# A change to a kernel

A Trainium2 kernel in raw Bass. Each change is traced through the code before it is run; then its result is given, and at the end why.

## The inputs

The reference program's inputs, by name, type and shape:

~~~text
L0_attn_a_x: float32 [32, 256, 128]
L0_attn_a_Wq: float32 [128, 128]
L0_attn_a_Wk: float32 [128, 128]
L0_attn_a_Wq2: float32 [128, 128]
L0_attn_a_Wk2: float32 [128, 128]
L0_attn_a_Wv: float32 [128, 128]
L0_attn_a_Wproj: float32 [128, 128]
L0_attn_b_W_charge: float32 [1, 128]
L0_attn_b_b_charge: float32 [1]
L0_attn_b_W_shell: float32 [64, 128]
L0_attn_b_b_shell: float32 [64]
L0_attn_b_omega: float32 [32, 64]
L0_attn_b_rff_bias: float32 [32]
L0_attn_b_W_combine: float32 [64, 320]
L0_attn_b_W_v: float32 [128, 128]
L0_attn_b_b_v: float32 [128]
L0_attn_b_W_out: float32 [128, 128]
L0_attn_b_b_out: float32 [128]
L0_attn_b_log_temp: float32 []
L0_ffn_centroids: float32 [8, 128]
L0_ffn_ln_g: float32 [128]
L0_ffn_ln_b: float32 [128]
L0_ffn_w1: float32 [8, 128, 512]
L0_ffn_b1: float32 [8, 512]
L0_ffn_w2: float32 [8, 512, 128]
L0_ffn_b2: float32 [8, 128]
~~~

## The kernel

This version passes the check below. Parts that the changes do not touch are left out, as marked.

~~~python
import math
from contextlib import ExitStack
import concourse.bass as bass
from concourse import mybir
F32 = mybir.dt.float32
BF16 = mybir.dt.bfloat16
I32 = mybir.dt.int32
U32 = mybir.dt.uint32
U16 = mybir.dt.uint16
ALU = mybir.AluOpType
ACT = mybir.ActivationFunctionType
AX = mybir.AxisListType
# ... lines 13 to 20 left out
E = 8
CAP = TOKENS // E
F = 512
FC = F // P
SLOTS = CAP // P
# ... lines 26 to 38 left out
def wait_apart(eng, semaphore, value, passed):
    eng.wait_ge(semaphore, value)
    eng.sem_inc(passed, 1)
class Chain:
    def __init__(self, eng, sem):
        self.eng, self.sem, self.n = eng, sem, 0
    def __call__(self, ins):
        self.n += 1
        ins.then_inc(self.sem, 1)
        self.eng.wait_ge(self.sem, self.n)
def phase(nc, body, *args):
    used = []
    def sem(name):
        used.append(nc.alloc_semaphore(name))
# ... lines 53 to 56 left out
def build(nc, d):
    with ExitStack() as whole:
        def keep(name, shape, dt=F32):
            return whole.enter_context(nc.sbuf_tensor(name, shape, dt))
        k = {
# ... lines 62 to 66 left out
            "high_key": keep("high_key", [P, E, TILES], U16),
            "low_key": keep("low_key", [P, E, TILES], U16),
# ... lines 69 to 71 left out
            "cent": keep("cent", [P, E]),
# ... lines 73 to 76 left out
            "place": keep("place", [P, 2 * SLOTS, TILES], BF16),
            "eighth": keep("eighth", [P, 2 * SLOTS, TILES], BF16),
# ... lines 79 to 92 left out
            "b_consts": nc.alloc_semaphore("attention_b_consts"),
            "consts": nc.alloc_semaphore("expert_consts"),
            "norm_consts": nc.alloc_semaphore("norm_consts"),
# ... lines 96 to 193 left out
def attention_a(nc, sem, d, k):
# ... lines 195 to 198 left out
    GROUPS = [(0, 1, 0), (1, 1, 0), (0, 1, 1), (1, 1, 1), (0, 0, 0), (0, 0, 1)]
    LAG = 3
    DIAGONAL = [n for n, (keys, queries, half) in enumerate(GROUPS) if keys == queries]
    MASKS = len(DIAGONAL)
    ROOMS = 3
    with ExitStack() as ctx:
# ... lines 205 to 254 left out
        def plan(eng, turn):
            turn(0, 0, 3)
            with eng.Fori(0, (B - 4) // 2) as i:
# ... lines 258 to 264 left out
        def later(g):
            return not isinstance(g, int) or g > 0
        with nc.Block() as block:
# ... lines 268 to 277 left out
            def _(pool):
# ... lines 279 to 281 left out
                def add(g, t):
                    pool.wait_ge(terms_done, 3 * (PER * g + t + 1))
                    if later(g):
# ... lines 285 to 295 left out
                def turn(g, par, more):
                    if more:
                        add(g + 1, 1)
                    for n in DIAGONAL:
                        mask(g, n)
                    if more >= 2:
                        add(g + 2, 0)
                plan(pool, turn)
            @block.scalar
            def _(act):
                def normalise(g):
                    if later(g):
# ... lines 308 to 312 left out
                def copy_xt(g):
                    act.wait_ge(xt_done, g + 1)
                    if later(g):
# ... lines 316 to 332 left out
                def copy_first(g, n):
                    for b in range(2):
                        unit = 2 * (STEPS * g + n) + b
                        act.wait_ge(first_done, unit + 1)
                        if later(g) or n >= 2:
                            act.wait_ge(patt_done, unit - 3)
                        act.activation(first[n % 2][:, b, :], p_first[b][:], ACT.Identity).then_inc(first_copied, 1)
                def copy_z(g):
                    act.wait_ge(z_done, STEPS * (g + 1))
                    if later(g):
# ... lines 343 to 354 left out
                def turn(g, par, more):
                    copy_first(g, 0)
                    copy_first(g, 1)
                    if later(g):
                        copy_z(g - 1)
                    copy_first(g, 2)
                    if more:
                        spread_queries(g + 1, 1 - par, (0, 1))
                    copy_first(g, 3)
                    if more:
                        spread_queries(g + 1, 1 - par, (2, 3))
                    copy_first(g, 4)
                    if more:
                        copy_v(g + 1, 1 - par)
                        copy_keys(g + 1, 1 - par)
                    if more >= 2:
                        copy_xt(g + 2)
                    copy_first(g, 5)
                    if more >= 3:
                        normalise(g + 3)
# ... lines 375 to 377 left out
            def _(dve):
                dve.tensor_reduce(own[:], k["ident"][:].rearrange("p (r j e) -> p j r e", r=4, j=4), AX.XY, ALU.add).then_inc(own_done, 1)
                dve.wait_ge(weights, 128)
                def rotate(g, t):
                    dve.wait_ge(proj_done, PER * g + t + 1)
                    if later(g):
# ... lines 384 to 391 left out
                def product(g, n):
                    for b in range(2):
# ... lines 394 to 396 left out
                        if b == 0 and (later(g) or n >= LAG):
# ... lines 398 to 412 left out
                def turn(g, par, more):
                    product(g, 0)
                    if more:
                        rotate(g + 1, 1)
                    product(g, 1)
                    product(g, 2)
                    if later(g):
                        add_x(g - 1)
                    product(g, 3)
                    product(g, 4)
                    product(g, 5)
                    if more >= 2:
                        rotate(g + 2, 0)
# ... lines 426 to 428 left out
            def _(pe):
                pe.wait_ge(weights, 128)
                def turn_xn(g):
                    pe.wait_ge(xn_done, PER * g + PER)
                    if later(g):
# ... lines 434 to 437 left out
                def projection(g, t):
# ... lines 439 to 441 left out
                    elif later(g):
# ... lines 443 to 456 left out
                def turn_side(g, side):
# ... lines 458 to 460 left out
                    for half in range(HALVES):
                        for t in range(PER):
                            at_col = (half * PER + t) * P
                            mm = pe.transpose(p_turn[:, at_col:at_col + P], roped[:, t, side, half, :], k["ident"][:])
                    mm.then_inc(turned, 1)
                def scores(g, par, n):
                    keys, queries, half = GROUPS[n]
# ... lines 468 to 471 left out
                    if later(g) or n > 0:
                        pe.wait_ge(first_copied, unit)
                    for kind in range(KINDS):
                        for b in range(2):
                            rows = slice(32 * (2 * b + kind), 32 * (2 * b + kind) + 32)
                            if kind and (later(g) or unit + b > 2):
                                pe.wait_ge(patt_done, unit + b - 2)
                            out = p_second[(2 * n + b) % ROOMS] if kind else p_first[b]
                            pe.matmul(out[:], k_t[par][rows, half, keys * P:(keys + 1) * P],
                                      q_t[par][rows, half, :, queries * P:(queries + 1) * P],
                                      start=True, stop=True).then_inc(second_done if kind else first_done, 1)
                def z(g, par, n):
                    keys, queries, half = GROUPS[n]
# ... lines 485 to 488 left out
                    if n == 0:
                        pe.wait_ge(v_copied, PER * g + PER)
                        if later(g):
                            pe.wait_ge(z_copied, g)
                    for b in range(2):
                        for c in range(4):
                            h = 4 * (2 * half + b) + c
# ... lines 496 to 516 left out
                def turn(g, par, more):
                    scores(g, par, 0)
                    if later(g):
                        z(g - 1, 1 - par, 4)
                    if more:
                        projection(g + 1, 1)
                    scores(g, par, 1)
                    if later(g):
                        z(g - 1, 1 - par, 5)
                    scores(g, par, 2)
                    if later(g):
                        output(g - 1)
                    z(g, par, 0)
                    if more:
                        turn_side(g + 1, 0)
                    scores(g, par, 3)
                    z(g, par, 1)
                    if more:
                        values(g + 1)
                    scores(g, par, 4)
                    z(g, par, 2)
                    if more:
                        turn_side(g + 1, 1)
                    if more >= 2:
                        turn_xn(g + 2)
                    scores(g, par, 5)
                    z(g, par, 3)
                    if more >= 2:
                        projection(g + 2, 0)
# ... lines 546 to 549 left out
def normalise_for_experts(nc, sem, d, k, norm_rows, layer):
# ... lines 551 to 553 left out
    with ExitStack() as ctx:
# ... lines 555 to 562 left out
        scores = sb("scores", [P, E, TILES])
        flip = sb("flip", [P, E, TILES], I32)
        key = sb("key", [P, E, TILES], I32)
# ... lines 566 to 574 left out
        def plan(eng, turn):
            with eng.Fori(0, steps // NB - 1) as i:
# ... lines 577 to 582 left out
        with nc.Block() as block:
# ... lines 584 to 590 left out
                def turn(g, b, i):
                    sp.wait_ge(norm_done, GROUP * g + GROUP)
                    sp.dma_start(rows[:, at(GROUP * g, GROUP), :], norm[b][:]).then_inc(stored[b], 16)
# ... lines 594 to 597 left out
            def _(dve):
                def turn(g, b, i):
                    dve.wait_ge(stored[b], ROOM + 16 * i)
                    dve.wait_ge(turned, g + 1)
                    for j in range(GROUP):
                        n = GROUP * g + j
                        dve.tensor_scalar(norm[b][:, j, :], k["x"][:, at(n), :].rearrange("p a e -> p (a e)"), k["rstd_2"][:, at(n)],
                                          k["shift_2"][:, at(n)], ALU.mult, ALU.add).then_inc(norm_done, 1)
                plan(dve, turn)
                dve.wait_ge(scored, steps + 2)
                dve.tensor_scalar(scores[:, :, :], p_sc[:, :].rearrange("p (n e) -> p e n", e=E), 0.0, None, ALU.add).then_inc(kept, 1)
# ... lines 609 to 619 left out
            def _(pe):
                pe.wait_ge(k["norm_consts"], 16 * 3)
                def turn_rows(g, b):
                    pe.wait_ge(norm_done, GROUP * g + GROUP)
                    pe.wait_ge(copied, g + 1)
                    for j in range(GROUP):
                        mm = pe.transpose(p_t[b % 2][:, j * P:(j + 1) * P], norm[b % NB][:, j, :], k["ident"][:])
                    mm.then_inc(turned, 1)
                turn_rows(0, 0)
                def turn(g, b, i):
                    if not isinstance(g, int) or g < steps - 1:
                        turn_rows(g + 1, b + 1)
                    pe.wait_ge(copied, g + 3)
                    for j in range(GROUP):
                        mm = pe.matmul(p_sc[:, at((GROUP * g + j) * E, E)], norm_t[b % 2][:, j, :], k["cent"][:],
                                       start=True, stop=True)
                    mm.then_inc(scored, 1)
# ... lines 637 to 640 left out
                def turn(g, b, i):
                    act.wait_ge(turned, g + NB + 1)
                    act.wait_ge(scored, g + 1)
                    act.activation(norm_t[b % 2][:], p_t[b % 2][:, :].rearrange("p (j q) -> p j q", j=GROUP),
                                   ACT.Identity, bias=k["bias"][:, 0:1], scale=k["gain"][:, 0:1]).then_inc(copied, 1)
                plan(act, turn)
def experts(nc, sem, d, k, norm_rows, ffn_rows, layer):
# ... lines 648 to 653 left out
    with ExitStack() as ctx:
# ... lines 655 to 658 left out
        digits, weight, before = k["digits"], k["weight"], k["before"]
# ... lines 660 to 683 left out
        need = sb("need", [P, 1])
        rank = sb("rank", [P, TILES])
        within = sb("within", [P, TILES])
        chosen = [sb(f"chosen{i}", [P, TILES], BF16) for i in range(2)]
        upto = sb("upto", [P, TILES])
        order = sb("order", [P, TILES])
        slot = sb("slot", [P, TILES])
        slot_i = sb("slot_i", [P, TILES], I32)
        low = sb("low", [P, TILES], I32)
        high = sb("high", [P, TILES], I32)
        low_b = sb("low_b", [P, TILES], BF16)
        high_b = sb("high_b", [P, TILES], BF16)
        lane_of = sb("lane_of", [P, CHUNKS, LOW, per], BF16)
        sixteenth = sb("sixteenth", [P, HIGH, TILES], BF16)
        tile_is = sb("tile_is", [P, HIGH, TILES], BF16)
        tile_of = sb("tile_of", [P, 2, HIGH, TILES], BF16)
        quarters = sb("quarters", [P, LOW])
        fold = sb("fold", [P, 2, 2, SLOTS])
        tok_hi = sb("tok_hi", [P, SLOTS])
        index = [sb(f"index{i}", [P, SLOTS], U32) for i in range(3)]
        w1 = [sb(f"w1_{i}", [P, F]) for i in range(2)]
        w2 = [sb(f"w2_{i}", [P, FC, D]) for i in range(2)]
        b1 = [sb(f"b1_{i}", [P, FC]) for i in range(2)]
        b2 = [sb(f"b2_{i}", [P, D]) for i in range(2)]
        rows = [sb(f"rows{i}", [P, SLOTS, D]) for i in range(2)]
        rows_t = sb("rows_t", [P, CAP])
        hid = sb("hid", [P, FC, CAP])
        first_row = sb("first_row", [P, P])
        yb = [sb(f"yb{i}", [P, SLOTS, D]) for i in range(2)]
        p_cnt = ps("p_cnt")
        p_rank = ps("p_rank")
        p_list = ps("p_list")
        p_t = ps("p_t")
        p_h = [ps(f"p_h{i}") for i in range(2)]
        p_y = [ps(f"p_y{i}") for i in range(2)]
        p_part = p_list[:, 2 * TILES:2 * TILES + LOW]
        p_idx = p_list[:, 2 * TILES + LOW:2 * TILES + LOW + 2 * SLOTS]
        x_done = sem(f"x_done_{tag}")
        wl = [sem(f"expert_loaded{i}_{tag}") for i in range(2)]
        reached = sem(f"reached_{tag}")
        counted = sem(f"counted_{tag}")
        sv = sem(f"search_step_{tag}")
        lv = sem(f"list_step_{tag}")
        prefixed = sem(f"prefixed_{tag}")
        topped = sem(f"topped_{tag}")
        tops_counted = sem(f"tops_counted_{tag}")
        marked = sem(f"marked_{tag}")
        ranked = sem(f"ranked_{tag}")
        chosen_done = sem(f"chosen_{tag}")
        chosen_ranked = sem(f"chosen_ranked_{tag}")
        lanes_done = sem(f"lanes_done_{tag}")
        tiles_done = sem(f"tiles_done_{tag}")
        parts_done = sem(f"parts_done_{tag}")
        parts_copied = sem(f"parts_copied_{tag}")
        listed = sem(f"listed_{tag}")
        index_done = sem(f"index_done_{tag}")
        gathered = [sem(f"gathered{i}_{tag}") for i in range(2)]
        rt_done = sem(f"rows_turned_{tag}")
        rt_copied = sem(f"rows_t_copied_{tag}")
        up_done = sem(f"up_done_{tag}")
        gelu_done = sem(f"gelu_done_{tag}")
        down_done = sem(f"down_done_{tag}")
        y_copied = sem(f"y_copied_{tag}")
        scattered = [sem(f"scattered{i}_{tag}") for i in range(2)]
# ... lines 748 to 758 stand in the diff
            if not isinstance(e, int):
                return True, (e - 1,), True
            lists = () if e == 0 or e > E - 1 else (e - 1,) if e < E - 1 else (e - 1, e)
            return e < E - 1, lists, e >= 2
        def list_of(l, par):
            return index[2] if isinstance(l, int) and l == E - 1 else index[par]
        SETUP = 11
        MARK_LINKS = 1 + 2 * PASSES + 2 * (HALF - 1) + 2 + 4 + 1
        SEARCH_LINKS = MARK_LINKS + 6
        PREFIXES = 2 * (HALF - 2)
        LIST_LINKS = 9
        with nc.Block() as block:
            @block.sync
            def _(sp):
                def turn(e, par, half):
                    if isinstance(e, int) and e >= E:
                        return
                    at = bass.ds(e, 1) if not isinstance(e, int) else slice(e, e + 1)
                    w1_src = d["L0_ffn_w1"][at, :, :].rearrange("a p f -> (a p) f")
                    w2_src = d["L0_ffn_w2"][at, :, :].rearrange("a (p c) n -> (a p) c n", c=FC)
                    b1_src = d["L0_ffn_b1"][at, :].rearrange("a (p c) -> (a p) c", c=FC)
                    b2_src = d["L0_ffn_b2"][at, :].broadcast_to([P, D])
                    if not isinstance(e, int) or e > 1:
                        sp.wait_ge(y_copied, 2 * e - 2)
                    sp.dma_start(w1[par][:], w1_src).then_inc(wl[par], 16)
                    sp.dma_start(w2[par][:], w2_src).then_inc(wl[par], 16)
                    sp.dma_start(b1[par][:], b1_src).then_inc(wl[par], 16)
                    sp.dma_start(b2[par][:], b2_src).then_inc(wl[par], 16)
                plan(sp, turn)
            @block.vector
            def _(dve):
                dve.wait_ge(consts, 16 * 6)
                dve.memset(ones[:], 1.0).then_inc(sv, 1)
                dve.memset(ones_f[:], 1.0).then_inc(sv, 1)
                dve.memset(avail[:], 1.0).then_inc(sv, 1)
                dve.tensor_copy(table[:], digits[:, HALF:PASSES, :, None].broadcast_to([P, HALF, CANDS, WIDE])).then_inc(sv, 1)
                dve.tensor_copy(first_cand[:], digits[:, HALF, :, None].broadcast_to([P, CANDS, WIDE])).then_inc(sv, 1)
                dve.tensor_copy(sixteenth[:, 0:SLOTS, :], eighth[:, 0:SLOTS, :]).then_inc(sv, 1)
                dve.tensor_scalar(sixteenth[:, SLOTS:HIGH, :], eighth[:, 0:SLOTS, :], float(SLOTS), None, ALU.add).then_inc(sv, 1)
                for half in range(2):
                    dve.tensor_reduce(fold[:, half, :, :], k["ident"][:].rearrange("p (c k h s) -> p h k s c", c=4, k=2, h=2)[:, half, :, :, :],
                                      AX.X, ALU.add).then_inc(sv, 1)
                dve.memset(first_row[:], 0.0).then_inc(sv, 1)
                dve.wait_ge(sv, SETUP - 1)
                dve.memset(first_row[0:1, :], 1.0).then_inc(sv, 1)
                dve.wait_ge(sv, SETUP)
                def listing(l, par):
                    done = [0]
                    def link(ins):
                        done[0] += 1
                        ins.then_inc(lv, 1)
                        dve.wait_ge(lv, LIST_LINKS * l + done[0])
                    def slots():
                        dve.wait_ge(chosen_ranked, l + 1)
                        link(dve.tensor_tensor_scan(upto[:], ones_f[:], p_list[:, TILES:2 * TILES], 0.0, ALU.mult, ALU.add))
                        link(dve.tensor_tensor(order[:], upto[:], p_list[:, 0:TILES], ALU.add))
                        link(dve.scalar_tensor_tensor(slot[:], order[:], 1.0, chosen[par][:], ALU.add, ALU.mult))
                    def parts():
                        link(dve.tensor_scalar(slot_i[:], slot[:], -1.0, None, ALU.add))
                        dve.tensor_scalar(low[:], slot_i[:], LOW - 1, None, ALU.bitwise_and).then_inc(lv, 1)
                        done[0] += 1
                        link(dve.tensor_scalar(high[:], slot_i[:], 6, None, ALU.arith_shift_right))
                    def narrow():
                        dve.tensor_copy(low_b[:], low[:]).then_inc(lv, 1)
# ... lines 823 to 827 left out
                    def tiles():
                        if not isinstance(l, int) or l > 0:
                            dve.wait_ge(listed, l)
                        for kind in range(2):
                            dve.tensor_tensor(tile_of[:, kind, :, :], tile_is[:], place[:, kind * SLOTS, None, :].broadcast_to([P, HIGH, TILES]),
# ... lines 833 to 842 left out
                    def result():
                        dve.wait_ge(listed, l + 1)
                        if not isinstance(l, int) or 1 < l < E - 1:
                            dve.wait_ge(scatters_seen, l - 1)
                        dve.tensor_scalar(tok_hi[:], p_idx[:, 0:SLOTS], float(P), None, ALU.mult).then_inc(index_done, 1)
                        dve.wait_ge(index_done, 2 * l + 1)
                        dve.tensor_tensor(list_of(l, par)[:], tok_hi[:], p_idx[:, SLOTS:2 * SLOTS], ALU.add).then_inc(index_done, 1)
                        assert done[0] == LIST_LINKS, done
                    return slots, parts, narrow, tiles_are, tiles, lane_chunk, copy_parts, result
                def turn(e, par, half):
                    seek, lists, _ = does(e)
# ... lines 854 to 861 left out
                    if isinstance(e, int) and e >= E:
                        return
                    at = bass.ds(e, 1) if not isinstance(e, int) else slice(e, e + 1)
                    if not seek:
                        dve.tensor_scalar(chosen[par][:], avail[:], 0.0, None, ALU.is_gt).then_inc(chosen_done, 1)
                        for l in lists:
# ... lines 868 to 874 left out
                    if lists:
                        slots, parts, narrow, tiles_are, tiles, lane_chunk, copy_parts, result = listing(lists[0], 1 - par)
# ... lines 877 to 919 left out
                    link(dve.tensor_tensor_scan(total[:], ones_f[:], p_rank[:, TILES:2 * TILES], 0.0, ALU.mult, ALU.add))
                    link(dve.tensor_tensor(rank[:], total[:], p_rank[:, 0:TILES], ALU.add))
                    link(dve.scalar_tensor_tensor(within[:], rank[:], need[:, 0:1], equal[:], ALU.is_lt, ALU.mult))
                    dve.tensor_tensor(chosen[par][:], within[:], above[:], ALU.add).then_inc(chosen_done, 1)
                    dve.wait_ge(chosen_done, e + 1)
                    link(dve.tensor_tensor(avail[:], avail[:], chosen[par][:], ALU.subtract))
                    assert done[0] == SEARCH_LINKS, done
                plan(dve, turn)
            @block.tensor
            def _(pe):
                pe.wait_ge(consts, 16 * 6)
                pe.wait_ge(sv, SETUP)
                def turn(e, par, half):
                    seek, lists, compute = does(e)
                    c = e - 2
                    rest = compute and (not isinstance(e, int) or c > 0)
                    def turn_rows(h):
                        if h == 0:
                            pe.wait_ge(gathered[par], 16 * SLOTS * half)
                            pe.wait_ge(wl[par], 64 * half)
                        if not isinstance(e, int) or c > 0 or h > 0:
                            pe.wait_ge(rt_copied, 2 * c + h)
                        for j in range(4):
                            mm = pe.transpose(p_t[:, j * P:(j + 1) * P], rows[par][:, 4 * h + j, :], k["ident"][:])
                        mm.then_inc(rt_done, 1)
                    def up(m):
                        f, h = m % FC, m // FC
                        pe.wait_ge(rt_copied, 2 * c + h + 1)
                        if m >= 2:
                            pe.wait_ge(gelu_done, 8 * c + m - 1)
                        pe.matmul(p_h[m % 2][:], w1[par][:, f:F:FC], rows_t[:, h * 512:(h + 1) * 512],
                                  start=True, stop=True).then_inc(up_done, 1)
                    def down(t, c=c, par=par):
                        pe.wait_ge(gelu_done, 8 * c + (4 if t < 4 else 8))
                        if t % 4 == 0 and (not isinstance(c, int) or c > 0):
                            pe.wait_ge(y_copied, 2 * c - 1 + t // 4)
                        pe.matmul(p_y[t // 4][:, (t % 4) * D:(t % 4 + 1) * D], first_row[:], b2[par][:], start=True, stop=False)
                        for f in range(FC):
                            mm = pe.matmul(p_y[t // 4][:, (t % 4) * D:(t % 4 + 1) * D], hid[:, f, t * P:(t + 1) * P], w2[par][:, f, :],
                                           start=False, stop=(f == FC - 1))
                        if t % 4 == 3:
                            mm.then_inc(down_done, 1)
                    def list_chunk(l, n):
                        pe.wait_ge(lanes_done, CHUNKS * l + 2 * n + 2)
                        if n == 0:
                            pe.wait_ge(tiles_done, 2 * l + 2)
                        for j in range(2 * per):
                            t = 2 * n * per + j
                            c = j % 4
                            mm = pe.matmul(p_part[32 * c:32 * c + 32, :], tile_of[:, :, :, t].rearrange("p k h -> p (k h)"),
                                           lane_of[:, t // per, :, t % per], start=(t < 4), stop=(t >= TILES - 4))
                        if n == CHUNKS // 2 - 1:
                            mm.then_inc(parts_done, 1)
                    def list_fold(l):
                        pe.wait_ge(parts_copied, l + 1)
                        for half in range(2):
                            mm = pe.matmul(p_idx[64 * half:64 * half + 64, :], quarters[:], fold[:, half, :, :].rearrange("p k s -> p (k s)"),
                                           start=True, stop=True)
                        mm.then_inc(listed, 1)
                    def rank_chosen(l, lpar):
                        pe.wait_ge(chosen_done, l + 1)
                        if not isinstance(l, int) or l > 0:
                            pe.wait_ge(index_done, 2 * l)
                        pe.matmul(p_list[:, 0:TILES], before[:], chosen[lpar][:], start=True, stop=True)
# ... lines 984 to 1005 stand in the diff
                                    list_chunk(E - 1, q)
                                list_fold(E - 1)
                            piece()
                        return
                    if lists:
                        l = lists[0]
                        for n, chunks in ((3, (0,)), (4, (1,)), (5, (2, 3))):
                            pieces[n] = [lambda q=q: list_chunk(l, q) for q in chunks] + pieces[n]
                        pieces[6] = [lambda: list_fold(l)] + pieces[6]
                    for n in range(PASSES):
                        for q in range(TILES // SPAN):
                            if q % 2 == 0:
                                pe.wait_ge(reached, 2 * PASSES * e + 2 * n + q // 2 + 1)
                            mm = pe.matmul(p_cnt[:, 0:SPAN * CANDS], ones[:],
                                           reach[:, q // 2, :, (q % 2) * SPAN:(q % 2 + 1) * SPAN],
                                           start=(q == 0), stop=(q == TILES // SPAN - 1))
                        mm.then_inc(counted, 1)
                        for piece in pieces[n]:
                            piece()
                        if n == HALF - 1:
                            pe.wait_ge(topped, e + 1)
                            pe.matmul(p_rank[:, 3 * TILES:4 * TILES], ones[:], higher[:], start=True, stop=True).then_inc(tops_counted, 1)
                    pe.wait_ge(marked, e + 1)
                    pe.matmul(p_rank[:, 0:TILES], before[:], equal[:], start=True, stop=True)
                    pe.matmul(p_rank[:, TILES:2 * TILES], ones[:], equal[:], start=True, stop=True)
                    pe.wait_ge(sv, SETUP + SEARCH_LINKS * e + MARK_LINKS)
                    pe.matmul(p_rank[:, 2 * TILES:3 * TILES], ones[:], above[:], start=True, stop=True).then_inc(ranked, 1)
                    for piece in pieces[PASSES]:
                        piece()
                    rank_chosen(e, par)
                    for piece in pieces[PASSES + 1]:
                        piece()
                plan(pe, turn)
            @block.scalar
            def _(act):
                act.wait_ge(k["norm_consts"], 16 * 3)
                for n in range(TILES):
                    act.activation(k["x"][:, n, :], k["x"][:, n, :], ACT.Identity, bias=k["shift"][:, n:n + 1],
                                   scale=k["rstd_1"][:, n:n + 1]).then_inc(x_done, 1)
                def turn(e, par, half):
                    _, _, compute = does(e)
                    if not compute:
                        return
                    c = e - 2
                    later = not isinstance(e, int) or c > 0
                    def copy_rows(h):
                        act.wait_ge(rt_done, 2 * c + h + 1)
                        if later:
                            act.wait_ge(up_done, 8 * c)
                        act.activation(rows_t[:, h * 512:(h + 1) * 512], p_t[:], ACT.Identity, bias=k["bias"][:, 0:1],
                                       scale=k["gain"][:, 0:1]).then_inc(rt_copied, 1)
                    def gelu(m):
                        f, h = m % FC, m // FC
                        act.wait_ge(up_done, 8 * c + m + 1)
                        if later:
                            act.wait_ge(down_done, 2 * c)
                        act.wait_ge(wl[par], 64 * half)
                        act.activation(hid[:, f, h * 512:(h + 1) * 512], p_h[m % 2][:], ACT.Gelu_apprx_tanh,
                                       bias=b1[par][:, f:f + 1]).then_inc(gelu_done, 1)
                    def copy_y(h, c, par):
                        act.wait_ge(down_done, 2 * c + h + 1)
                        if isinstance(c, int) and c == E - 1:
# ... lines 1068 to 1081 stand in the diff
            def _(pool):
                pool.wait_ge(consts, 16 * 6)
                def gather(l, lpar, seen):
                    if not isinstance(l, int) or l > 1:
                        pool.wait_ge(rt_done, 2 * l - 2)
                    if not isinstance(l, int) or 1 < l < E - 1:
                        pool.wait_ge(scattered[lpar], 16 * SLOTS * seen)
                        pool.sem_inc(scatters_seen, 1)
                    wait_apart(pool, index_done, 2 * l + 2, wait_passed)
                    for j in range(SLOTS):
                        pool.indirect_dma_start(rows[lpar][:, j, :], None, norm_rows,
                                                bass.IndirectOffsetOnAxis(ap=list_of(l, lpar)[:, j:j + 1], axis=0)).then_inc(gathered[lpar], 16)
                def scatter(c, par, half, h):
                    part = slice(h * SLOTS // 2, (h + 1) * SLOTS // 2)
                    wait_apart(pool, y_copied, 2 * c + h + 1, wait_passed)
                    for j in range(part.start, part.stop):
                        pool.indirect_dma_start(ffn_rows, bass.IndirectOffsetOnAxis(ap=list_of(c, par)[:, j:j + 1], axis=0),
                                                yb[par][:, j, :], None).then_inc(scattered[par], 16)
# ... lines 1100 to 1114 stand in the diff
def add_rows(nc, sem, k, rows_dram, out, layer):
    tag = f"r{layer}"
    steps = 8
    per = TILES // steps
    with ExitStack() as ctx:
        buf = [ctx.enter_context(nc.sbuf_tensor(f"buf{i}_{tag}", [P, per, D], F32)) for i in range(4)]
        loaded = [sem(f"rows_loaded{i}_{tag}") for i in range(4)]
        added = sem(f"rows_added_{tag}")
        measured = sem(f"rows_measured_{tag}")
        stored = sem(f"out_stored_{tag}")
        rows = rows_dram.rearrange("(n p) d -> p n d", p=P)
        out_v = out.rearrange("b (t p) d -> p (b t) d", p=P) if out is not None else None
        with nc.Block() as block:
            @block.sync
            def _(sp):
                for g in range(steps):
                    if g >= 4:
                        sp.wait_ge(added, g - 3)
                    sp.dma_start(buf[g % 4][:], rows[:, g * per:(g + 1) * per, :]).then_inc(loaded[g % 4], 16)
            if out is not None:
                @block.scalar
                def _(act):
                    for g in range(steps):
                        act.wait_ge(added, g + 1)
                        act.dma_start(out_v[:, g * per:(g + 1) * per, :], k["x"][:, g * per:(g + 1) * per, :]).then_inc(stored, 16)
                    act.wait_ge(stored, 16 * steps)
            @block.vector
            def _(dve):
                for g in range(steps):
                    dve.wait_ge(loaded[g % 4], 16 * (g // 4) + 16)
                    part = k["x"][:, g * per:(g + 1) * per, :]
                    dve.tensor_tensor(part, part, buf[g % 4][:], ALU.add).then_inc(added, 1)
                    if out is None:
                        dve.wait_ge(added, g + 1)
                        for n in range(g * per, (g + 1) * per):
                            dve.bn_stats(k["halves"][:, n, :], k["x"][:, n, :]).then_inc(measured, 1)
def attention_b(nc, sem, d, k):
    with ExitStack() as outer:
        def keep(name, shape, dt=F32):
            return outer.enter_context(nc.sbuf_tensor(f"{name}_ab", shape, dt))
        values = keep("values", [P, TILES, D])
        phases = keep("phases", [P, TILES, 2, RFF])
        powers = keep("powers", [P, TILES, NM])
        decay = k["decay"]
        features(nc, d, k, sem, values, phases, powers, decay)
        attend(nc, d, k, sem, values, phases, powers, decay)
def features(nc, d, k, sem, values, phases, powers, decay):
    W = FEAT + D
    TURN = 2 * PI
    steps = TILES // GROUP
    with ExitStack() as ctx:
        def sb(name, shape, dt=F32):
            return ctx.enter_context(nc.sbuf_tensor(f"{name}_fe", shape, dt))
        def ps(name):
            return ctx.enter_context(nc.psum_tensor(f"{name}_fe", [P, 512], F32))
        w_all = k["w_all"]
        w_shell = k["w_shell"]
        omega_t = k["omega_t"]
        b_shell = k["b_shell"]
        b_all = k["b_all"]
        b_rff = k["b_rff"]
        temp = k["temp"]
        small = [sb(f"small{i}", [P, 1]) for i in range(6)]
        a = [sb(f"a{i}", [P, GROUP, D]) for i in range(2)]
# ... lines 1179 to 1205 left out
        def plan(eng, turn):
            with eng.Fori(0, steps // 2 - 1) as i:
# ... lines 1208 to 1213 left out
        with nc.Block() as block:
# ... lines 1215 to 1220 left out
            def _(pe):
# ... lines 1222 to 1225 left out
                def turn_rows(g, par, i):
                    pe.wait_ge(a_done, GROUP * g + GROUP)
                    pe.wait_ge(copied[par], ROOM + i)
                    for j in range(GROUP):
                        mm = pe.transpose(p_t[par][:, j * P:(j + 1) * P], a[par][:, j, :], k["ident"][:])
                    mm.then_inc(turned[par], 1)
                turn_rows(0, 0, 0)
                def turn(g, par, i, more):
                    if more:
                        turn_rows(g + 1, 1 - par, i + par)
                    pe.wait_ge(copied[par], ROOM + i + 1)
                    pe.wait_ge(kept, ROOM + 4 * g)
                    for j in range(GROUP):
                        mm = pe.matmul(p_f[par][j // 2][:, (j % 2) * 256:(j % 2) * 256 + W], a_t[par][:, j, :], w_all[:],
                                       start=True, stop=True)
                    mm.then_inc(made[par], 1)
# ... lines 1242 to 1257 left out
                def turn(g, par, i, more):
                    if more:
                        normalise(g + 1, 1 - par, i + par)
                    act.wait_ge(turned[par], ROOM + i + 1)
                    act.wait_ge(made[par], ROOM + i)
                    act.activation(a_t[par][:], p_t[par][:, :].rearrange("p (j q) -> p j q", j=GROUP),
                                   ACT.Identity).then_inc(copied[par], 1)
# ... lines 1265 to 1276 left out
            def _(dve):
# ... lines 1278 to 1288 left out
                def turn(g, par, i, more):
                    dve.wait_ge(made[par], ROOM + i + 1)
                    for half in range(2):
                        part = at(GROUP * g + 2 * half, 2)
                        src = p_f[par][half][:, :].rearrange("p (t w) -> p t w", t=2)
                        dve.tensor_tensor(feat[:, part, :], src[:, :, 0:FEAT],
                                          b_all[:, None, 0:FEAT].broadcast_to([P, 2, FEAT]), ALU.add).then_inc(kept, 1)
                        dve.tensor_tensor(values[:, part, :], src[:, :, FEAT:W],
                                          b_all[:, None, FEAT:W].broadcast_to([P, 2, D]), ALU.add).then_inc(kept, 1)
                    dve.wait_ge(kept, ROOM + 4 + 4 * g + 4)
                    shell = feat[:, at(GROUP * g, GROUP), 0:SHELL]
                    dve.wait_ge(ss_done, ROOM + g)
                    dve.tensor_tensor(sq[:], shell, shell, ALU.mult).then_inc(squared, 1)
                    dve.wait_ge(squared, g + 1)
                    dve.tensor_reduce(ss[:, at(GROUP * g, GROUP)], sq[:], AX.X, ALU.add).then_inc(ss_done, 1)
# ... lines 1304 to 1320 left out
def attend(nc, d, k, sem, values, phases, powers, decay):
    KC = 3
    with ExitStack() as ctx:
# ... lines 1324 to 1372 left out
        def plan(eng, turn):
            turn(0, 0)
            with eng.Fori(0, (B - 4) // 2) as i:
# ... lines 1376 to 1414 left out
                def turn(g, par):
                    if there(g + 2):
                        products(g + 2, par)
                    if there(g + 1):
                        values_and_bias(g + 1, 1 - par)
# ... lines 1420 to 1466 left out
                def turn(g, par):
                    if there(g + 1):
                        combine(g + 1, 1 - par)
                    if there(g + 2):
                        turn_products(g + 2, par)
                    turn_probs(g, par)
                    if there(g + 1):
                        scores(g + 1, 1 - par)
                    if there(g - 1):
                        output(g - 1, 1 - par)
                    mix(g, par)
# ... lines 1478 to 1505 left out
                def turn(g, par):
                    exponentials(g, par)
                    if there(g + 1):
                        copy_phi(g + 1, 1 - par)
                    if there(g + 2):
                        copy_products(g + 2, par)
                    copy_o(g, par)
# ... lines 1513 to 1541 left out
                def turn(g, par):
                    copy_probs(g, par)
                    if there(g + 1):
                        logits(g + 1, 1 - par)
                    if there(g - 1):
                        add(g - 1, 1 - par)
# ... lines 1548 to 1568 left out
def _constants():
# ... lines 1570 to 1587 left out
    place = np.zeros((P, 2, SLOTS, TILES), np.float32)
    place[:, 0] = np.arange(TILES)
    place[:, 1] = p[:, None, None]
    c["c_place"] = place.reshape(P, 2 * SLOTS, TILES).astype(bfloat16)
    c["c_eighth"] = np.broadcast_to(np.tile(np.arange(SLOTS), 2)[None, :, None], (P, 2 * SLOTS, TILES)).astype(bfloat16)
# ... lines 1593 to 1618 left out
~~~

## The check

Each version is built for the chip and then run in the instruction-level simulator with its race detector on. The run must end, and the outputs must be finite and agree with the reference within bounds. A version can fail by a data race, a semaphore race, a deadlock, NaN or inf, wrong values, a read of memory that it has not written, or a refusal by the build. The simulator fills memory that was never written with NaN and refuses most reads of bytes that still belong to an earlier tile.

## Change 1, to the kernel above

~~~diff
--- before.py
+++ after.py
@@ -748,11 +748,11 @@
         scatters_seen = sem(f"scatters_seen_{tag}")
         wait_passed = sem(f"passed_{tag}")
         def plan(eng, turn):
-            for e in range(3):
+            for e in range(5):
                 turn(e, e % 2, e // 2)
-            with eng.Fori(0, (E - 4) // 2) as i:
-                turn(2 * i + 3, 1, i + 1)
-                turn(2 * i + 4, 0, i + 2)
+            with eng.Fori(0, (E - 6) // 2) as i:
+                turn(2 * i + 5, 1, i + 2)
+                turn(2 * i + 6, 0, i + 3)
             for e in range(E - 1, E + 2):
                 turn(e, e % 2, e // 2)
         def does(e):
@@ -984,22 +984,21 @@
                         pe.matmul(p_list[:, TILES:2 * TILES], ones[:], chosen[lpar][:], start=True, stop=True).then_inc(chosen_ranked, 1)
                     pieces = [[] for _ in range(PASSES + 2)]
                     if compute:
-                        pieces = [[], [], [], [lambda: turn_rows(0)], [lambda: turn_rows(1), lambda: up(0)],
-                                  [lambda: up(1)], [lambda: up(2), lambda: up(3)], [lambda: up(4), lambda: up(5)],
-                                  [lambda: up(6), lambda: up(7), lambda: down(0)],
-                                  [lambda: down(1), lambda: down(2), lambda: down(3)]]
+                        pieces = [[], [], [], [lambda: turn_rows(0)], [lambda: turn_rows(1)], [lambda: up(0)], [lambda: up(1)],
+                                  [lambda: up(2), lambda: up(3)], [lambda: up(4), lambda: up(5)], [lambda: up(6), lambda: up(7)]]
                     if rest:
-                        pieces[0] = [lambda: down(4, c - 1, 1 - par), lambda: down(5, c - 1, 1 - par)]
-                        pieces[1] = [lambda: down(6, c - 1, 1 - par), lambda: down(7, c - 1, 1 - par)]
+                        late = [lambda t=t: down(t, c - 1, 1 - par) for t in range(SLOTS)]
+                        for n, some in enumerate((late[0:2], late[2:4], late[4:6], late[6:7], late[7:8])):
+                            pieces[n] = some + pieces[n]
                     if isinstance(e, int) and e == E + 1:
-                        pieces.append([lambda t=t: down(t) for t in range(4, 8)])
+                        pieces.append([lambda t=t: down(t) for t in range(SLOTS)])
                     if not seek:
                         for n, piece in enumerate(sum(pieces, [])):
                             if lists and n == 4:
                                 for q in range(CHUNKS // 2):
                                     list_chunk(E - 2, q)
                                 list_fold(E - 2)
-                            if lists and n == 8:
+                            if lists and n == 10:
                                 rank_chosen(E - 1, (E - 1) % 2)
                             if lists and n == 14:
                                 for q in range(CHUNKS // 2):
@@ -1068,14 +1067,14 @@
                             act.wait_ge(scattered[par], 16 * SLOTS * (half - 1))
                         act.activation(yb[par][:, 4 * h:4 * h + 4, :], p_y[h][:, :].rearrange("p (t n) -> p t n", n=D),
                                        ACT.Identity).then_inc(y_copied, 1)
-                    if later:
-                        copy_y(1, c - 1, 1 - par)
-                    copy_rows(0)
-                    copy_rows(1)
+                    for h in range(2):
+                        if later:
+                            copy_y(h, c - 1, 1 - par)
+                        copy_rows(h)
                     for m in range(8):
                         gelu(m)
-                    copy_y(0, c, par)
                     if isinstance(e, int) and e == E + 1:
+                        copy_y(0, c, par)
                         copy_y(1, c, par)
                 plan(act, turn)
             @block.gpsimd
@@ -1100,15 +1099,15 @@
                 def turn(e, par, half):
                     _, lists, compute = does(e)
                     if compute and (not isinstance(e, int) or e > 2):
-                        scatter(e - 3, 1 - par, half, 1)
+                        for h in range(2):
+                            scatter(e - 3, 1 - par, half, h)
                     if lists:
                         gather(lists[0], 1 - par, half - 1 + par)
                     for l in lists[1:]:
                         gather(l, par, half)
-                    if compute:
-                        scatter(e - 2, par, half, 0)
                     if isinstance(e, int) and e == E + 1:
-                        scatter(e - 2, par, half, 1)
+                        for h in range(2):
+                            scatter(e - 2, par, half, h)
                 plan(pool, turn)
                 for par in range(2):
                     pool.wait_ge(scattered[par], 16 * SLOTS * (E // 2))
~~~

### Trace

1. The diff, hunk by hunk.
- `plan`: turns 0 to 4 become Python integers; the loop covers `2*i+5` and `2*i+6` over `(E-6)//2` trips; `E-1` to `E+1` still follow.
- Tensor engine: all of expert c's `down` moves to the next turn (pieces 0 to 4), `up` moves later, and `rank_chosen(E-1)` moves from n == 8 to n == 10. It touches `p_y`, `p_h`, `hid`, `w2`, `b2`.
- Scalar engine: both `copy_y` calls move to the next turn, interleaved with `copy_rows`. It touches `yb`, `p_y`, `p_t`, `rows_t`, `y_copied`.
- Pool: both scatter halves move to the next turn, before the gather. It touches `scattered`, `index`, `yb`.

2. Does the plan still cover each turn once? `SLOTS` is `CAP // P`; `late` covers 8 tiles, `slice(4*h, 4*h+4)` fills `yb`, and `rows_t` holds two halves of 512, so CAP is 1024 and SLOTS is 8. Ten `pieces` lists give PASSES = 8. With E = 8 the loop makes one trip: e = 5 with half 2, e = 6 with half 3. Turns 0-4, 5-6, 7-9 are complete, and the halves equal e//2. Integer turns 3 and 4 take the integer branches: `1 < l < E - 1` holds for l = 2 and 3 in both `gather` and `result`, so `scatters_seen` is incremented and awaited alike. `e > 1` keeps the loader's wait.

3. PSUM `p_y`. `down(0, c)` waits `y_copied >= 2c-1`, which is the h = 0 copy of expert c-1; `down(4, c)` waits 2c, its h = 1 copy. The scalar engine issues copies in the order (c-1,0), (c-1,1), so the counts keep their meaning. While `copy_y(0)` reads `p_y[0]`, the tensor engine writes `p_y[1]`, another bank. Each tile's `start=True` bias matmul clears the bank's bits, but the preceding tile's group is finished by then; this is the order that the Trainium skill's PSUM page needs for two groups that both use `start=True` in one bank and quadrant.

4. `hid` and deferred weights. In turn e, late `down` reads `hid` of c-1. `gelu(m)` for c waits `down_done >= 2c`, both halves of expert c-1, so `hid` is not overwritten early. Could that cycle with `up`? `up(2)` waits `gelu_done >= 8c+1`, hence `down_done >= 2c`; down 7 sits in pieces[4], before `up(2)` in pieces[7]. No cycle.
`w2[1-par]` and `b2[1-par]` must live one turn longer: the reload for expert e waits `y_copied >= 2*e-2`, both copies of expert e-2. That is after its last `down`. Example: expert 3's load waits 4, met in scalar turn 4 (c = 2, copying expert 1); its first reader is turn 5. The final one, expert 7, waits 12, met in turn 8, and is read in turn 9. The tensor engine's `wl` wait stays in `turn_rows(0)`, in the turn before the deferred `down`.

5. Tensor and scalar interleave in turn e. Tensor order: d0-d5, d6, rows 0, d7, rows 1, up0, up1 and so on. Scalar order: `copy_y(0)`, `copy_rows(0)`, `copy_y(1)`, `copy_rows(1)`, gelus. Rows 1 waits `rt_copied >= 2c+1`, from `copy_rows(0)`, which needs d3 and rows 0 only. `copy_y(1)` needs d7, issued before rows 1. `copy_rows` also waits `up_done >= 8c`, complete from the previous turn. Every needed event lies earlier on its engine.
`up(0)` rewrites `p_h[0]`, last read by gelu 6 of c-1; late d4 waited `gelu_done >= 8(c-1)+8`, so that read has finished.

6. `yb` reuse. `copy_y` has a direct `scattered` wait only for c = 7. What guards c = 2? `gather(2)` in turn 3 waits `scattered[0] >= 128*1`, with seen = half-1+par = 1. Expert 0's sixteen-count increments for all eight DMAs total 128, now issued just before in the same turn. Rows 2 then pass `gathered`, the tensor engine and `gelu` to `copy_y`, so the order is transitive. At e = 4, seen = 1 covers expert 1; at e = 7, seen = 3 covers experts 0, 2, 4. Each threshold is the total issued, so a partial completion cannot meet it.
For c = 7, half = 4 asks 384 on `scattered[1]`: experts 1, 3, 5, the last in Pool turn 8. Expert 7's scatter waits on the copies themselves.

7. `index` lists. Scatter now reads `index` later. `result` for l waits `scatters_seen >= l-1`, which follows the complete scatter of l-2, so the list is intact. Expert 7 uses `index[2]`; `scatter(e-2)` at e = 9 passes integer 7 and selects it.

8. Does that wait make a cycle in a seeking turn? Vector `result` for l = e-1 also needs `listed`, which the tensor engine gives in pieces[6], after d7 in pieces[4]. From d7 the route is `copy_y(1)`, both scatters, the gather's wait and the `scatters_seen` increment; none of them needs the Vector engine to go past `result`. The gather's other wait there, `rt_done >= 2l-2`, belongs to turn e-1.

9. Turn 7, the tight place. Flattened: 0-5 are d0-d5, 6 d6, 7 rows 0, 8 d7, 9 rows 1, 10 up0, 11 up1, 12-17 up2-up7: 18 entries. At n = 4 list 6 is summed and folded. At n = 10 `rank_chosen(7)` waits `index_done >= 14`, the result of list 6, which needs `scatters_seen >= 5`, hence expert 4 scattered, `y_copied >= 10`, and d7 of c-1 = 4, at n = 8. That is already issued. At n = 8, still before d7, it would have been a cycle; the move closes it. Rows 1 at n = 9 depends only on `copy_rows(0)`. n = 14 exists, so list 7 is built. `gather(7)` waits `rt_done >= 12`, given at n = 9. The Vector lines for these lists are partly left out, but their tensor order is unchanged.
`p_list` is not reused with an open group: fold 6 comes before `rank_chosen(7)`, and its start waits `index_done`.

10. Tail. Turn 8 has no lists. Turn 9 runs d0-d7 of expert 6, rows, ups, then eight `down(t)` with defaults c = 7. `down(0)` waits `y_copied >= 13`, from `copy_y(0, 6)` earlier in the same scalar turn. The closing `copy_y(0)` and `copy_y(1)` make 16. Pool scatters experts 0-6 in turns 3-9 and 7 at the end, four per parity, so the last wait of 16*8*4 is met.

11. Builder matters: no new tensor, semaphore or operand form appears; the lambdas bind t by default and run inside their turn.

12. The forecast is a pass. The riskiest new arrangement is turn 7, where the list wait depends on a scatter whose producing `down` moved; `if lists and n == 10` places it after d7 and closes it. For the reused `yb`, the gather's `scattered[lpar]` wait closes it.

Verdict before the run: it passes the check (chance of passing: 90 in 100).

### Result

The version passed the check.

## Why change 1 passed

A near version deadlocked:

~~~text
DeadlockException: Deadlock detected!
simulate(): machine quiescent with 52 timeline(s) still parked — deadlock:
  core 0 I-3475: parked on SemWait { wait: SyncWait { sync_type: semaphore, id: 130, ant_name: Some("y_copied_e0"), wait_mode: sem_ge_imm, wait_value: Some(10), wait_reg: None }, receive_overhead_ns: 0 }
  core 0 I-4518: parked on SemWait { wait: SyncWait { sync_type: semaphore, id: 133, ant_name: Some("scatters_seen_e0"), wait_mode: sem_ge_imm, wait_value: Some(5), wait_reg: None }, receive_overhead_ns: 7 }
[cut]
~~~

From that version to this one:

~~~diff
--- before.py
+++ after.py
@@ -999,5 +999,5 @@
                                     list_chunk(E - 2, q)
                                 list_fold(E - 2)
-                            if lists and n == 8:
+                            if lists and n == 10:
                                 rank_chosen(E - 1, (E - 1) % 2)
                             if lists and n == 14:
~~~

The riskiest place is turn 7, where the Tensor engine works through the pieces in one fixed order and `rank_chosen(E - 1, ...)` sits among them. That call waits `index_done >= 14`, the end of list 6. The Vector engine's `result` for list 6 first waits `scatters_seen >= 5`. The Pool raises that count in `gather(6)`, after both scatters of expert 4, which wait `y_copied` 9 and 10. `y_copied` 10 is the h = 1 copy, which needs `down_done` 10, set by `down(7)` of expert 4.

With the downs deferred, the flattened list is d0 to d6 at 0 to 6, rows at 7, d7 at 8, rows at 9. The call runs before the piece of the same n. At `n == 8` it therefore stood in front of d7 and closed a cycle; at `n == 10` d7 is already issued.

The near version's message shows two of these values: a wait for `y_copied_e0` at 10, and one for `scatters_seen_e0` at 5, likely `result`. The Tensor wait is not in the printed part. In the earlier kernel `n == 8` was safe because d4 to d7 of the previous expert were entries 0 to 3. The deciding rule comes from the code: each engine's instruction order and its waits.

On a chip. No chip run of this version is shown, and a pass in the simulator leaves that open.

The trace in hindsight. The forecast was right. Step 9 decided it: it laid out the 18 entries, put d7 at 8, followed `index_done >= 14` back to `scatters_seen >= 5` and `y_copied >= 10`, and named the cycle that `n == 8` would make. The near version parked at exactly those last two values. Steps 1 and 4 overstate the move: in the earlier kernel d4 to d7, the h = 1 copy and the h = 1 scatter already stood in the next turn, so only d0 to d3 and the h = 0 halves change turn, and `w2` and `b2` were already read there. This does not touch the forecast. The pass settles in the simulator the doubts of steps 4 and 6 over `hid`, the weights and `yb`. Step 9 left the Vector lines for the two last lists partly unseen, and PASSES = 8 in step 2 was inferred from the ten `pieces` lists.

To carry over. When work is deferred to a later turn of a software pipeline, recount every position written as a literal index into the reordered list. For a wait inserted there, follow its semaphores through the other engines and check that no link needs a piece that the same engine issues later.
